# Modulated Mamba-2 block followed by a thresholded softmax mixture of experts

A Trainium2 kernel in Tile, and a series of changes to it. Each change is traced through the code, then its result is given.

The kernel walks over blocks of 512 tokens, each cut into four chunks of 128, and runs them through normalization, input projection, causal convolution, a chunked state-space scan, output projection and a gated expert layer. Each stage is a Python generator, and a heap of virtual times decides the order in which the stages are traced; Tile derives the semaphores from that traced order. `take` and `give` hand out the eight PSUM banks, each a one-slot tag, with a cap per use from `MOST`. Decay sums are computed with heads on partitions, turned to token-major in `tok_major`, and spread to all partitions through a DRAM tile into `wide`. TensorE does projections, transposes and chunk products, while ScalarE, VectorE and GpSimd share the elementwise work.

## The inputs

The reference program's inputs, by name, type and shape:

~~~text
L0_attn_hidden_states: float32 [8, 2048, 256]
L0_attn_W_in: float32 [256, 1288]
L0_attn_conv_w: float32 [768, 4]
L0_attn_conv_b: float32 [768]
L0_attn_dt_bias: float32 [8]
L0_attn_A_log: float32 [8]
L0_attn_D: float32 [8]
L0_attn_norm_w: float32 [512]
L0_attn_W_out: float32 [512, 256]
L0_ffn_gate_w: float32 [256, 8]
L0_ffn_gate_b: float32 [8]
L0_ffn_expert_w: float32 [8, 256, 256]
L0_ffn_expert_b: float32 [8, 256]
L0_c: float32 [8, 256]
L0_wmod: float32 [256, 1536]
~~~

## The kernel

This version passes the check below.

~~~python
import heapq
from contextlib import ExitStack
import concourse.bass as bass
import concourse.tile as tile
from concourse import mybir
from concourse.bass import ts
from concourse.masks import make_identity, make_upper_triangular
from concourse._compat import with_exitstack
F32 = mybir.dt.float32
AF = mybir.ActivationFunctionType
ALU = mybir.AluOpType
AX = mybir.AxisListType
P = 128
D_STATE = 128
D_CONV = 4
HEADDIM = 64
THRESHOLD = 0.1
EPS = 1e-5
GATE_MIN = 0.25
@with_exitstack
def kernel_body(
    ctx: ExitStack,
    tc: tile.TileContext,
    x: bass.AP,
    w_in: bass.AP,
    conv_w: bass.AP,
    conv_b: bass.AP,
    dt_bias: bass.AP,
    a_log: bass.AP,
    d_skip: bass.AP,
    norm_w: bass.AP,
    w_out: bass.AP,
    gate_w: bass.AP,
    gate_b: bass.AP,
    expert_w: bass.AP,
    expert_b: bass.AP,
    cond: bass.AP,
    wmod: bass.AP,
    out: bass.AP,
):
    nc = tc.nc
    B, L, DM = x.shape
    NPROJ = w_in.shape[1]
    DI = w_out.shape[0]
    NH = dt_bias.shape[0]
    NE = gate_w.shape[1]
    CD = conv_w.shape[0]
    KD = DM // P
    MI = DI // P
    MC = CD // P
    MB, MCC = MI, MI + 1
    T = 512
    NC = T // P
    NSB = L // T
    HALO = D_CONV - 1
    QD = P // NC
    assert NH <= QD and NH == 2 * MI and D_STATE == P and L % T == 0 and DI == NH * HEADDIM and DI <= 512 and CD == DI + 2 * P
    n_names = [0]
    def new(pool, shape, tag, bufs=None):
        n_names[0] += 1
        kw = {} if bufs is None else {"bufs": bufs}
        return pool.tile(shape, F32, tag=tag, name=f"{tag}_{n_names[0]}", **kw)
    const = ctx.enter_context(tc.tile_pool(name="const", bufs=1))
    psum = ctx.enter_context(tc.tile_pool(name="psum", bufs=1, space=bass.MemoryType.PSUM))
    N_BANKS = 8
    MOST = {"ex": 3, "pj": 2, "y": 2, "m": 4}
    ident = new(const, [P, P], "ident")
    make_identity(nc, ident)
    masks = new(const, [P, 2, P], "masks")
    ones, upper = masks[:, 0, :], masks[:, 1, :]
    nc.gpsimd.memset(ones, 1.0)
    make_upper_triangular(nc, upper, val=1.0, diag=True)
    neg_half = new(const, [P, NC], "neg_half")
    nc.gpsimd.memset(neg_half, -0.5)
    io = ctx.enter_context(tc.tile_pool(name="io", bufs=5))
    pb = ctx.enter_context(tc.tile_pool(name="per_batch", bufs=2))
    blk = ctx.enter_context(tc.tile_pool(name="block", bufs=2))
    chk = ctx.enter_context(tc.tile_pool(name="chunk", bufs=2))
    sml = ctx.enter_context(tc.tile_pool(name="small", bufs=2))
    dram = ctx.enter_context(tc.tile_pool(name="dram", bufs=2, space=bass.MemoryType.DRAM))
    order = [(b, s) for b in range(B) for s in range(NSB)]
    def load(b, s):
        xt = new(io, [P, NC, DM], "xt")
        nc.sync.dma_start(out=xt, in_=x[b, ts(s, T), :].rearrange("(c p) d -> p c d", p=P))
        return xt
    def columns(dst, src, first, count):
        nc.sync.dma_start(
            out=dst, in_=src[:, first : first + count].rearrange("(k p) n -> p k n", p=P)
        )
    cond_sb = new(sml, [B, DM], "cond_sb", bufs=1)
    nc.scalar.dma_start(out=cond_sb, in_=cond)
    nc.scalar.activation(cond_sb, cond_sb, AF.Silu)
    wpp = [new(blk, [P, KD, T], "ht1") for _ in range(2)]
    w_in_sb = new(const, [P, KD, NPROJ], "w_in_sb")
    wgate = new(const, [P, KD, 2, DM], "wgate")
    wo_n = new(const, [P, MI, DM], "wo_n")
    we_sb = new(const, [P, KD, NE, DM], "we_sb")
    conv_w_sb = new(const, [P, MC, D_CONV], "conv_w_sb")
    conv_b_sb = new(const, [P, MC], "conv_b_sb")
    norm_sb = new(const, [P, MI], "norm_sb")
    gate_w_sb = new(const, [P, KD, QD], "gate_w_sb")
    nc.gpsimd.memset(gate_w_sb, 0.0)
    d_ch = new(const, [P, MI], "d_ch")
    eb_sb = new(const, [P, NC, DM], "eb_sb")
    nc.gpsimd.memset(eb_sb, 0.0)
    heads = {name: new(const, [P, 1], name) for name in ("dt_bias", "a_log")}
    for t in heads.values():
        nc.gpsimd.memset(t, 0.0)
    heads["gate_b"] = new(const, [P, NE], "gate_b")
    w_dt = new(const, [P, KD, QD], "w_dt")
    nc.gpsimd.memset(w_dt, 0.0)
    a_neg = new(const, [P, 1], "a_neg")
    first_x = new(io, [P, NC, DM], "xt")
    for c in range(NC):
        nc.sync.dma_start(out=first_x[:, c, :], in_=x[0, ts(c, P), :])
    columns(wpp[0], wmod, 0, 2 * DM)
    columns(w_in_sb[:, :, DI:], w_in, DI, NPROJ - DI)
    with nc.allow_non_contiguous_dma(reason="small vectors, an element or a few per partition"):
        nc.sync.dma_start(out=conv_w_sb, in_=conv_w.rearrange("(m p) k -> p m k", p=P))
        nc.sync.dma_start(out=conv_b_sb, in_=conv_b.rearrange("(m p) -> p m", p=P))
        columns(w_in_sb[:, :, :DI], w_in, 0, DI)
        for name, v in (("dt_bias", dt_bias), ("a_log", a_log)):
            for c in range(NC):
                nc.sync.dma_start(
                    out=heads[name][c * QD : c * QD + NH, :], in_=v.unsqueeze(1)
                )
        for q in range(2):
            nc.sync.dma_start(
                out=d_ch[ts(q, HEADDIM), :],
                in_=d_skip.rearrange("(m q) -> q m", q=2)[q].partition_broadcast(HEADDIM),
            )
        second_x = load(*order[1])
        nc.sync.dma_start(out=norm_sb, in_=norm_w.rearrange("(m p) -> p m", p=P))
        nc.sync.dma_start(out=wo_n, in_=w_out.rearrange("(m p) o -> p m o", p=P))
        for g, part in enumerate((2, 5)):
            columns(wgate[:, :, g, :], wmod, part * DM, DM)
        columns(wpp[1], wmod, 3 * DM, 2 * DM)
        nc.sync.dma_start(
            out=gate_w_sb[:, :, :NE], in_=gate_w.rearrange("(k p) e -> p k e", p=P)
        )
    nc.sync.dma_start(out=heads["gate_b"], in_=gate_b.partition_broadcast(P))
    def expert_weights():
        for c in range(NC):
            nc.sync.dma_start(out=eb_sb[c * QD : c * QD + NE, c, :], in_=expert_b)
        for e in range(NE):
            nc.sync.dma_start(
                out=we_sb[:, :, e, :], in_=expert_w[e].rearrange("(k p) o -> p k o", p=P)
            )
            yield 2.0
    def head_weights():
        nc.gpsimd.tensor_copy(w_dt[:, :, :NH], w_in_sb[:, :, DI + CD : NPROJ])
        nc.scalar.activation(a_neg, heads["a_log"], AF.Exp)
        nc.gpsimd.tensor_scalar(a_neg, a_neg, -1.0, None, ALU.mult)
        yield
    events, clock, n_events = [], [0.0], [0]
    def at(time, stage):
        heapq.heappush(events, (time, n_events[0], stage))
        n_events[0] += 1
    def after(delay, stage):
        at(clock[0] + delay, stage)
    def run():
        while events:
            clock[0], _, stage = heapq.heappop(events)
            delay = next(stage, None)
            if delay is not None:
                after(delay, stage)
    free_at, holder = [-1e9 + i for i in range(N_BANKS)], [None] * N_BANKS
    bank_of = {}
    def take(use, count=1):
        while True:
            now = clock[0]
            idle = sorted((t, i) for i, t in enumerate(free_at) if t <= now)
            held = sum(h == use and t > now for h, t in zip(holder, free_at))
            if len(idle) >= count and held + count <= MOST[use]:
                break
            yield 0.2
        got = []
        for _, i in idle[:count]:
            free_at[i], holder[i] = 1e9, use
            got.append(new(psum, [P, 512], f"bank{i}"))
            bank_of[got[-1].tensor.name] = i
        return got[0] if count == 1 else got
    def give(ps):
        free_at[bank_of.pop(ps.tensor.name)] = clock[0] + READ_TIME
    def until(d, *steps):
        while any(step not in d for step in steps):
            yield 0.2
    info = [{} for _ in order]
    gated, carry = {}, {}
    def per_head(t):
        return t.unsqueeze(2).to_broadcast([P, NH, HEADDIM])
    def by_head(t):
        return t.rearrange("p (h d) -> p h d", d=HEADDIM)
    def over(t):
        return t.unsqueeze(2).to_broadcast([P, NC, NE])
    def fetch(n):
        info[n]["x"] = (first_x, second_x)[n] if n < 2 else load(*order[n])
        yield
    mod_pp = new(const, [P, 4, KD, B], "mod_pp")
    ct = new(const, [P, KD, B], "ct")
    def condition():
        for k in range(KD):
            ps = yield from take("m")
            nc.tensor.transpose(ps[:, :B], cond_sb[:, ts(k, P)], ident[:B, :B])
            nc.scalar.copy(ct[:, k, :], ps[:, :B])
            give(ps)
        yield from modulation(0, 30.0)
    def warm():
        ps = yield from take("m")
        yield 40.9
        for _ in range(WARM):
            nc.tensor.matmul(ps[:, :P], ones, upper, start=True, stop=True)
        give(ps)
    def modulation(half, later=1.0):
        ps = yield from take("m")
        for n in range(2):
            for d in range(KD):
                for k in range(KD):
                    nc.tensor.matmul(
                        ps[:, ts(n * KD + d, B)], wpp[half][:, k, n * DM + d * P :][:, :P],
                        ct[:, k, :], start=(k == 0), stop=(k == KD - 1),
                    )
        yield later
        for n in range(2):
            nc.vector.tensor_scalar(
                mod_pp[:, 2 * half + n], ps[:, ts(n, KD * B)].rearrange("p (d b) -> p d b", b=B),
                float(n), None, ALU.add,
            )
        give(ps)
    def output_weights():
        for m in range(MI):
            nc.gpsimd.tensor_scalar(
                wo_n[:, m, :], wo_n[:, m, :], norm_sb[:, m : m + 1], None, ALU.mult
            )
        yield
    def batch_gates(b):
        rows = new(pb, [P, KD, P], "rows", bufs=1)
        nc.vector.tensor_copy(rows, ct[:, :, b : b + 1].to_broadcast([P, KD, P]))
        yield 1.0
        ps = yield from take("m")
        for k in range(KD):
            nc.tensor.matmul(
                ps, rows[:, k, :], wgate[:, k].rearrange("p g n -> p (g n)"),
                start=(k == 0), stop=(k == KD - 1),
            )
        yield 2.5
        sign = new(pb, [P, 2 * DM], "sign", bufs=1)
        gates = new(pb, [P, 2, DM], "gates")
        gf = gates.rearrange("p g n -> p (g n)")
        nc.vector.tensor_scalar(sign, ps, 0.0, 2.0, ALU.is_ge, ALU.mult)
        nc.vector.tensor_scalar(gf, ps, -1.0, None, ALU.mult)
        nc.vector.scalar_tensor_tensor(gf, ps, GATE_MIN, gf, ALU.max, ALU.max)
        nc.vector.scalar_tensor_tensor(gf, sign, -1.0, gf, ALU.add, ALU.mult)
        give(ps)
        yield 3.0
        wo = new(pb, [P, MI, DM], "wo")
        nc.gpsimd.tensor_mul(wo, wo_n, gates[:, 0:1, :].to_broadcast([P, MI, DM]))
        gated[b] = wo, gates[:, 1:2, :]
    def inv_sqrt(res, src, scale):
        n = res.shape[1]
        nc.gpsimd.tensor_scalar(res, src, scale, EPS, ALU.mult, ALU.add)
        nc.gpsimd.tensor_tensor(res, res, neg_half[:, :n], ALU.pow)
    def statistics(src, mv, c):
        stats = new(sml, [P, 6], "stats")
        nc.vector.bn_stats(stats, src[:, c, :])
        nc.vector.bn_aggr(mv[:, c, :], stats)
    def modulated(src, mv, b, half, keep):
        rstd = new(sml, [P, NC], "rstd")
        inv_sqrt(rstd, mv[:, :, 1], 1.0)
        yield 3.0
        shift = new(sml, [P, NC], "shift")
        nc.vector.scalar_tensor_tensor(shift, mv[:, :, 0], -1.0, rstd, ALU.mult, ALU.mult)
        yield 1.5
        xn = new(blk, [P, NC, DM], "xn", bufs=1)
        for c in range(NC):
            nc.scalar.activation(
                xn[:, c, :], src[:, c, :], AF.Identity,
                bias=shift[:, c : c + 1], scale=rstd[:, c : c + 1],
            )
            yield 0.6
        yield 6.0
        ht = new(blk, [P, KD, T], f"ht{half}", bufs=1 + half)
        for d in range(KD):
            ps = yield from take("m")
            for c in range(NC):
                nc.tensor.transpose(ps[:, ts(c, P)], xn[:, c, ts(d, P)], ident)
            yield 1.0
            nc.scalar.activation(
                ht[:, d, :], ps, AF.Identity,
                bias=mod_pp[:, 2 * half, d, b : b + 1],
                scale=mod_pp[:, 2 * half + 1, d, b : b + 1],
            )
            give(ps)
            yield 0.8
        yield 1.0
        keep["ht", half] = ht
    def first_norm(n):
        b, s = order[n]
        d = info[n]
        yield from until(d, "x")
        mv = new(sml, [P, NC, 2], "mv0")
        for c in range(NC):
            statistics(d["x"], mv, c)
            yield 0.6
        yield from modulated(d["x"], mv, b, 0, d)
    def conv(n, m, ps):
        acc = info[n]["xbc"][:, m, :]
        nc.scalar.activation(
            acc, ps, AF.Identity,
            bias=conv_b_sb[:, m : m + 1], scale=conv_w_sb[:, m, HALO : HALO + 1],
        )
        nc.scalar.copy(info[n]["halo"][:, m, :], ps[:, T - HALO :])
        yield 1.1
        for k in range(HALO):
            ahead = HALO - k
            nc.vector.scalar_tensor_tensor(
                acc[:, ahead:], ps[:, : T - ahead], conv_w_sb[:, m, k : k + 1], acc[:, ahead:],
                ALU.mult, ALU.add,
            )
            if k == HALO - 1:
                give(ps)
                info[n]["conv", m] = True
            yield 0.75
    def conv_ahead(n):
        if order[n][1] == 0:
            return
        halo = info[n - 1]["halo"]
        def taps(k):
            return conv_w_sb[:, :, k : k + 1].to_broadcast([P, MC, HALO - k])
        fix = info[n]["fix"] = new(blk, [P, MC, HALO], "fix")
        nc.gpsimd.tensor_mul(fix, halo, taps(0))
        for k in range(1, HALO):
            part = new(sml, [P, MC, HALO], "fix_part")[:, :, : HALO - k]
            nc.gpsimd.tensor_mul(part, halo[:, :, k:], taps(k))
            nc.gpsimd.tensor_add(fix[:, :, : HALO - k], fix[:, :, : HALO - k], part)
            yield 0.8
        info[n]["fixed"] = True
    def project_xbc(n):
        d = info[n]
        yield from until(d, ("ht", 0))
        ht = d["ht", 0]
        after(5.0, conv_ahead(n))
        d["halo"] = new(blk, [P, MC, HALO], "halo")
        d["xbc"] = new(blk, [P, MC, T], "xbc")
        for m in range(MC):
            ps = yield from take("pj")
            for k in range(KD):
                nc.tensor.matmul(
                    ps, w_in_sb[:, k, DI + m * P : DI + (m + 1) * P], ht[:, k, :],
                    start=(k == 0), stop=(k == KD - 1),
                )
            after(2.0, conv(n, m, ps))
            if m == 0:
                after(1.9, steps_of_time(n))
            yield XBC_STEP
    def silu_xbc(n):
        d = info[n]
        yield from until(d, *(("conv", m) for m in range(MC)))
        xbc = d["xbc"]
        if order[n][1] > 0:
            yield from until(d, "fixed")
            nc.vector.tensor_add(xbc[:, :, :HALO], xbc[:, :, :HALO], info[n]["fix"])
            yield 0.4
        for m in range(0, MC, 2):
            nc.scalar.activation(xbc[:, m : m + 2, :], xbc[:, m : m + 2, :], AF.Silu)
            yield 2.0
        d["xbc_silu"] = True
    def silu_z(n, m, ps):
        nc.scalar.activation(info[n]["zs"][:, m, :], ps, AF.Silu)
        info[n]["z_silu", m] = True
        give(ps)
        yield
    def project_z(n):
        d = info[n]
        yield from until(d, "xbc")
        ht = d["ht", 0]
        d["zs"] = new(blk, [P, MI, T], "zs")
        for m in range(MI):
            ps = yield from take("pj")
            for k in range(KD):
                nc.tensor.matmul(
                    ps, w_in_sb[:, k, ts(m, P)], ht[:, k, :],
                    start=(k == 0), stop=(k == KD - 1),
                )
            after(2.2, silu_z(n, m, ps))
            yield Z_STEP
    def steps_of_time(n):
        d = info[n]
        ht = d["ht", 0]
        dt_ps = yield from take("m")
        for k in range(KD):
            for c in range(NC):
                nc.tensor.matmul(
                    dt_ps[ts(c, QD), :P], w_dt[:, k, :], ht[:, k, ts(c, P)],
                    start=(k == 0), stop=(k == KD - 1), skip_group_check=True,
                )
        yield 1.0
        dtv = new(sml, [P, P], "dtv", bufs=1)
        e = new(sml, [P, P], "sp_e", bufs=1)
        u = new(sml, [P, P], "sp_u", bufs=1)
        ln = new(sml, [P, P], "sp_l", bufs=1)
        dt = new(sml, [P, P], "dt", bufs=1)
        nc.vector.tensor_scalar(dtv, dt_ps[:, :P], heads["dt_bias"], None, ALU.add)
        give(dt_ps)
        nc.vector.scalar_tensor_tensor(e, dtv, -1.0, dtv, ALU.mult, ALU.min)
        yield 0.6
        nc.scalar.activation(e, e, AF.Exp)
        yield 0.5
        nc.vector.tensor_scalar(u, e, 1.0, None, ALU.add)
        yield 0.3
        nc.scalar.activation(ln, u, AF.Ln)
        yield 1.8
        nc.vector.scalar_tensor_tensor(u, u, 1.0, e, ALU.subtract, ALU.subtract)
        nc.vector.scalar_tensor_tensor(dt, dtv, 0.0, ln, ALU.max, ALU.add)
        nc.vector.tensor_sub(dt, dt, u)
        cs = new(sml, [P, P], "cs", bufs=1)
        nc.vector.tensor_scalar(u, dt, a_neg, None, ALU.mult)
        nc.vector.tensor_tensor_scan(cs, ones, u, 0.0, ALU.mult, ALU.add)
        yield 4.0
        d["cs_d"] = new(dram, [P, P], "cs_d")
        nc.sync.dma_start(out=d["cs_d"], in_=cs)
        nc.scalar.activation(e, cs, AF.Exp, bias=cs[:, P - 1 : P], scale=-1.0)
        yield 7.0
        t_ps = yield from take("m")
        for i, t in enumerate((dt, cs, e)):
            nc.tensor.transpose(t_ps[:, ts(i, P)], t, ident)
        yield 1.0
        tok_major = d["tok"] = new(sml, [P, 3, NC, NH], "tok_major", bufs=3)
        turned = t_ps[:, : 3 * P].rearrange("p (n c q) -> p n c q", n=3, q=QD)
        nc.vector.tensor_copy(tok_major, turned[:, :, :, :NH])
        give(t_ps)
    def spread(n, c):
        yield from until(info[n], "cs_d")
        wide = info[n]["wide", c] = new(chk, [P, NH, P], "wide")
        nc.sync.dma_start(
            out=wide, in_=info[n]["cs_d"][c * QD : c * QD + NH, :].partition_broadcast(P)
        )
        yield
    def within(n, c):
        d = info[n]
        yield from until(d, "tok", ("wide", c))
        xbc, tok_major, wide = d["xbc"], d["tok"], d["wide", c]
        tok = ts(c, P)
        bt, ct_ = xbc[:, MB, tok], xbc[:, MCC, tok]
        w = new(chk, [P, NH, P], "w", bufs=3)
        for h in range(NH):
            nc.scalar.activation(
                w[:, h, :], wide[:, h, :], AF.Relu, bias=tok_major[:, 1, c, h : h + 1], scale=-1.0
            )
            if h % 4 == 3:
                yield 1.6
        yield from until(d, "xbc_silu")
        x_ps, b_ps = yield from take("m", 2)
        for m in range(MI):
            nc.tensor.transpose(x_ps[:, ts(m, P)], xbc[:, m, tok], ident)
        nc.tensor.transpose(b_ps[:, :P], bt, ident)
        nc.tensor.matmul(b_ps[:, P : 2 * P], bt, ct_, start=True, stop=True)
        nc.scalar.activation(wide, wide, AF.Exp)
        nc.scalar.activation(w, w, AF.Exp, scale=-1.0)
        yield 1.2
        xdt = new(chk, [P, DI], "xdt", bufs=3)
        nc.vector.tensor_tensor(
            by_head(xdt), by_head(x_ps[:, :DI]), per_head(tok_major[:, 0, c, :]), ALU.mult
        )
        both = new(chk, [P, 2, P], "both")
        nc.vector.tensor_mul(both, b_ps[:, : 2 * P].rearrange("p (n i) -> p n i", n=2), masks)
        bm, sm = both[:, 0, :], both[:, 1, :]
        give(x_ps)
        give(b_ps)
        last = s_of(n) == NSB - 1 and c == NC - 1
        yield 1.0
        if not last:
            xdec = new(chk, [P, DI], "xdec", bufs=1)
            nc.gpsimd.tensor_tensor(
                by_head(xdec), by_head(xdt), per_head(tok_major[:, 2, c, :]), ALU.mult
            )
        yield 0.6
        nc.vector.tensor_tensor(w, w, sm[:, None, :].to_broadcast([P, NH, P]), ALU.mult)
        yield 1.8
        cw = new(chk, [P, NH, P], "cw", bufs=3)
        nc.gpsimd.tensor_tensor(cw, wide, ct_[:, None, :].to_broadcast([P, NH, P]), ALU.mult)
        yield 2.0
        if c > 0:
            yield from until(d, ("state", c - 1))
        elif s_of(n) > 0:
            yield from until(info[n - 1], ("state", NC - 1))
        yield 3.5
        state = carry.get("state") if (s_of(n), c) != (0, 0) else None
        if not last:
            st_ps = yield from take("m")
            nc.tensor.matmul(st_ps[:, :DI], bm, xdec, start=True, stop=True)
            behind = new(blk, [P, DI], "state", bufs=4)
            if state is not None:
                nc.gpsimd.tensor_tensor(
                    by_head(behind), by_head(state), per_head(wide[:, :, P - 1]), ALU.mult
                )
            carry["state"] = behind
        d["state", c] = True
        d["parts", c] = [(xdt, w)] if state is None else [(xdt, w), (state, cw)]
        yield 1.5
        if not last:
            if state is None:
                nc.vector.tensor_copy(behind, st_ps[:, :DI])
            else:
                nc.vector.tensor_add(behind, st_ps[:, :DI], behind)
            give(st_ps)
        if c % 2:
            yield 1.5
            yield from outputs(n, c - 1)
    def outputs(n, first):
        d = info[n]
        xbc, g = d["xbc"], d["zs"]
        pair = yield from take("y", 2)
        for j, y_ps in enumerate(pair):
            parts = d["parts", first + j]
            for i, (lhs, rhs) in enumerate(parts):
                for h in range(NH):
                    m, q = divmod(h, 2)
                    nc.tensor.matmul(
                        y_ps[ts(q, HEADDIM), ts(m, P)], lhs[:, ts(h, HEADDIM)], rhs[:, h, :],
                        start=(i == 0 and m == 0), stop=(i == len(parts) - 1),
                        skip_group_check=True,
                    )
        yield from until(d, *(("z_silu", m) for m in range(MI)))
        for j, y_ps in enumerate(pair):
            c = first + j
            tok = ts(c, P)
            yield 1.4
            y = y_ps.rearrange("p (m t) -> p m t", m=MI)
            for m in range(MI):
                nc.vector.scalar_tensor_tensor(
                    y[:, m, :], xbc[:, m, tok], d_ch[:, m : m + 1], y[:, m, :],
                    ALU.mult, ALU.add,
                )
            nc.vector.tensor_tensor(g[:, :, tok], y, g[:, :, tok], ALU.mult)
            give(y_ps)
            yield 1.8
            if c == 0:
                d["sqs"] = new(sml, [P, NC, P], "sqs", bufs=1)
            sq = new(chk, [P, MI, P], "sq", bufs=1)
            nc.scalar.activation(sq, g[:, :, tok], AF.Square)
            yield 0.8
            nc.gpsimd.tensor_add(sq[:, 0:2, :], sq[:, 0:2, :], sq[:, 2:4, :])
            nc.gpsimd.tensor_add(d["sqs"][:, c, :], sq[:, 0, :], sq[:, 1, :])
            d["y", c] = True
    def s_of(n):
        return order[n][1]
    def output(n):
        b, s = order[n]
        d = info[n]
        yield from until(d, *(("y", c) for c in range(NC)))
        wo = gated[b][0]
        yield 5.0
        s_ps = yield from take("m")
        for c in range(NC):
            nc.tensor.transpose(s_ps[:, ts(c, P)], d["sqs"][:, c, :], ident)
        yield 1.2
        ms = new(sml, [P, NC], "ms")
        nc.vector.tensor_reduce(ms, s_ps.rearrange("p (c t) -> p c t", c=NC), AX.X, ALU.add)
        give(s_ps)
        yield 0.9
        rs = new(sml, [P, NC], "rs")
        inv_sqrt(rs, ms, 1.0 / DI)
        yield 1.0
        d["mv"] = new(sml, [P, NC, 2], "mv1")
        for c in range(NC):
            o_ps = yield from take("m")
            for m in range(MI):
                nc.tensor.matmul(
                    o_ps[:, :DM], d["zs"][:, m, ts(c, P)], wo[:, m, :],
                    start=(m == 0), stop=(m == MI - 1),
                )
            after(2.2, residual(n, c, o_ps, rs))
            yield OUT_STEP
    def residual(n, c, o_ps, rs):
        x1 = info[n]["x"]
        nc.vector.scalar_tensor_tensor(
            x1[:, c, :], o_ps[:, :DM], rs[:, c : c + 1], x1[:, c, :], ALU.mult, ALU.add
        )
        give(o_ps)
        statistics(x1, info[n]["mv"], c)
        info[n]["x1", c] = True
        yield
    def gate_weights(n):
        b, s = order[n]
        d = info[n]
        yield from until(d, *(("x1", c) for c in range(NC)))
        yield from modulated(d["x"], d["mv"], b, 1, d)
        ht = d["ht", 1]
        yield 4.0
        lg_ps = yield from take("m")
        for k in range(KD):
            for c in range(NC):
                nc.tensor.matmul(
                    lg_ps[ts(c, QD), :P], gate_w_sb[:, k, :], ht[:, k, ts(c, P)],
                    start=(k == 0), stop=(k == KD - 1), skip_group_check=True,
                )
        yield 1.2
        head = new(sml, [P, P], "head", bufs=1)
        nc.scalar.copy(head, lg_ps[:, :P])
        yield 3.5
        nc.tensor.transpose(lg_ps[:, P : 2 * P], head, ident)
        yield 1.0
        lg = new(sml, [P, NC, NE], "lg")
        red = new(sml, [P, NC], "red")
        wsum = new(sml, [P, NC], "wsum")
        nc.vector.tensor_add(
            lg,
            lg_ps[:, P : 2 * P].rearrange("p (c q) -> p c q", q=QD)[:, :, :NE],
            heads["gate_b"][:, None, :].to_broadcast([P, NC, NE]),
        )
        give(lg_ps)
        nc.vector.tensor_reduce(red, lg, AX.X, ALU.max)
        nc.vector.tensor_sub(lg, lg, over(red))
        yield 1.5
        nc.scalar.activation(lg, lg, AF.Exp)
        yield 1.2
        nc.vector.tensor_reduce(red, lg, AX.X, ALU.add)
        nc.vector.reciprocal(red, red)
        nc.vector.tensor_mul(lg, lg, over(red))
        wt = d["wt"] = new(sml, [P, NC, QD], "wt")
        nc.gpsimd.memset(wt[:, :, NE:], 0.0)
        w = wt[:, :, :NE]
        nc.vector.scalar_tensor_tensor(w, lg, THRESHOLD, lg, ALU.is_ge, ALU.mult)
        nc.vector.tensor_reduce(wsum, w, AX.X, ALU.add)
        nc.vector.scalar_tensor_tensor(wsum, wsum, 0.0, wsum, ALU.is_equal, ALU.add)
        nc.vector.reciprocal(wsum, wsum)
        nc.vector.tensor_mul(w, w, over(wsum))
        yield 8.0
        wt_ps = yield from take("m")
        nc.tensor.transpose(wt_ps[:, :P], wt.rearrange("p c q -> p (c q)"), ident)
        yield 1.0
        d["wtt"] = new(sml, [P, P], "wtt")
        nc.scalar.copy(d["wtt"], wt_ps[:, :P])
        give(wt_ps)
    def weighted(n, c, e, ps, res):
        wt = info[n]["wt"]
        per = 512 // DM
        for q in range(per):
            nc.vector.scalar_tensor_tensor(
                res, ps[:, ts(q, DM)], wt[:, c, e + q : e + q + 1], res, ALU.mult, ALU.add
            )
            if q == per - 1:
                give(ps)
            yield 0.5
        if e + per == NE:
            b, s = order[n]
            nc.gpsimd.tensor_mul(res, res, gated[b][1][:, 0, :])
            x1 = info[n]["x"]
            nc.gpsimd.tensor_add(x1[:, c, :], x1[:, c, :], res)
            if c == NC - 1:
                yield 1.5
                nc.sync.dma_start(
                    out=out[b, ts(s, T), :].rearrange("(c p) d -> p c d", p=P), in_=x1
                )
    def experts(n):
        d = info[n]
        yield from until(d, "wtt")
        ht, wtt = d["ht", 1], d["wtt"]
        per = 512 // DM
        res = new(blk, [P, NC, DM], "res")
        half = P // 2
        pair = yield from take("m", 2)
        for j in range(2):
            for q, b_ps in enumerate(pair):
                rows = ts(q, half)
                nc.tensor.matmul(
                    b_ps[:, ts(j, DM)], wtt[rows, :], eb_sb[rows, 2 * q + j, :],
                    start=True, stop=True,
                )
        yield 1.2
        for q, b_ps in enumerate(pair):
            nc.scalar.copy(res[:, 2 * q : 2 * q + 2, :].rearrange("p c o -> p (c o)"), b_ps)
            give(b_ps)
            yield 0.6
        for c in range(NC):
            for e in range(0, NE, per):
                ps = yield from take("ex")
                for k in range(KD):
                    nc.tensor.matmul(
                        ps, ht[:, k, ts(c, P)],
                        we_sb[:, k, e : e + per, :].rearrange("p e o -> p (e o)"),
                        start=(k == 0), stop=(k == KD - 1),
                    )
                after(2.2, weighted(n, c, e, ps, res[:, c, :]))
                yield PERIOD / NC / (NE // per)
    READ_TIME = 4.5
    WARM = 15
    PERIOD, XBC_STEP, Z_STEP, OUT_STEP = 70.0, 6.0, 3.5, 4.4
    STARTS = (
        (fetch, -20.0), (first_norm, -9.0), (project_xbc, 11.5), (project_z, 42.0),
        (silu_xbc, 47.5), (output, 128.0), (gate_weights, 156.0), (experts, 198.0),
    )
    at(-30.0, condition())
    at(-30.0, warm())
    at(12.0, head_weights())
    at(60.0, expert_weights())
    at(20.0, output_weights())
    at(30.0, modulation(1))
    for n in range(len(order)):
        start = n * PERIOD
        for stage, delay in STARTS:
            at(start + delay, stage(n))
        if order[n][1] == 0:
            at(start + 40.0, batch_gates(order[n][0]))
        for c in range(NC):
            at(start + c * PERIOD / NC + 44.0, spread(n, c))
            at(start + c * PERIOD / NC + 54.0, within(n, c))
    run()
_INS = [
    "L0_attn_hidden_states", "L0_attn_W_in", "L0_attn_conv_w", "L0_attn_conv_b",
    "L0_attn_dt_bias", "L0_attn_A_log", "L0_attn_D", "L0_attn_norm_w", "L0_attn_W_out",
    "L0_ffn_gate_w", "L0_ffn_gate_b", "L0_ffn_expert_w", "L0_ffn_expert_b", "L0_c", "L0_wmod",
]
def kernel(**inputs):
    import numpy as _np
    import concourse.bacc as _bacc
    import concourse.tile as _tile
    from concourse import mybir as _mybir
    from concourse.bass_utils import run_bass_kernel_spmd as _run
    nc = _bacc.Bacc("TRN2", target_bir_lowering=False, num_devices=1)
    arrays, args = {}, []
    for name in _INS:
        a = _np.ascontiguousarray(inputs[name])
        arrays[f"in_{name}_dram"] = a
        args.append(
            nc.dram_tensor(
                f"in_{name}_dram", a.shape, _mybir.dt.from_np(a.dtype), kind="ExternalInput"
            ).ap()
        )
    shape = inputs[_INS[0]].shape
    args.append(nc.dram_tensor("out_0_dram", shape, F32, kind="ExternalOutput").ap())
    with _tile.TileContext(nc) as tc:
        kernel_body(tc, *args)
    r = _run(nc, [arrays], core_ids=[0])
    return r.results[0]["out_0_dram"]
~~~

## The check

Each version is built for the chip and then run in the instruction-level simulator with its race detector on. The run must end, and the outputs must be finite and agree with the reference within bounds. A version can fail by a data race (a PSUM bank conflict among them), a semaphore race, a deadlock, NaN or inf, wrong values, a read of memory that it has not written, or a refusal by the build. The simulator fills memory that was never written with NaN and refuses most reads of bytes that still belong to an earlier tile. Tile gives a tile its slot at its first write; tiles of one tag take their slots in the order in which the code first writes them, while other ready work may be reordered; a deadlock over slots is found when the kernel is built.

## Change 1, to the kernel above

~~~diff
--- before.py
+++ after.py
@@ -109,11 +109,9 @@
     heads["gate_b"] = new(const, [P, NE], "gate_b")
     w_dt = new(const, [P, KD, QD], "w_dt")
     nc.gpsimd.memset(w_dt, 0.0)
-    a_neg = new(const, [P, 1], "a_neg")
-    first_x = new(io, [P, NC, DM], "xt")
-    for c in range(NC):
-        nc.sync.dma_start(out=first_x[:, c, :], in_=x[0, ts(c, P), :])
+    a_pos = new(const, [P, 1], "a_pos")
     columns(wpp[0], wmod, 0, 2 * DM)
+    first_x = load(0, 0)
     columns(w_in_sb[:, :, DI:], w_in, DI, NPROJ - DI)
     with nc.allow_non_contiguous_dma(reason="small vectors, an element or a few per partition"):
         nc.sync.dma_start(out=conv_w_sb, in_=conv_w.rearrange("(m p) k -> p m k", p=P))
@@ -149,8 +147,7 @@
             yield 2.0
     def head_weights():
         nc.gpsimd.tensor_copy(w_dt[:, :, :NH], w_in_sb[:, :, DI + CD : NPROJ])
-        nc.scalar.activation(a_neg, heads["a_log"], AF.Exp)
-        nc.gpsimd.tensor_scalar(a_neg, a_neg, -1.0, None, ALU.mult)
+        nc.scalar.activation(a_pos, heads["a_log"], AF.Exp)
         yield
     events, clock, n_events = [], [0.0], [0]
     def at(time, stage):
@@ -202,16 +199,10 @@
         for k in range(KD):
             ps = yield from take("m")
             nc.tensor.transpose(ps[:, :B], cond_sb[:, ts(k, P)], ident[:B, :B])
-            nc.scalar.copy(ct[:, k, :], ps[:, :B])
+            nc.vector.tensor_copy(ct[:, k, :], ps[:, :B])
             give(ps)
-        yield from modulation(0, 30.0)
-    def warm():
-        ps = yield from take("m")
-        yield 40.9
-        for _ in range(WARM):
-            nc.tensor.matmul(ps[:, :P], ones, upper, start=True, stop=True)
-        give(ps)
-    def modulation(half, later=1.0):
+        yield from modulation(0)
+    def modulation(half):
         ps = yield from take("m")
         for n in range(2):
             for d in range(KD):
@@ -220,7 +211,6 @@
                         ps[:, ts(n * KD + d, B)], wpp[half][:, k, n * DM + d * P :][:, :P],
                         ct[:, k, :], start=(k == 0), stop=(k == KD - 1),
                     )
-        yield later
         for n in range(2):
             nc.vector.tensor_scalar(
                 mod_pp[:, 2 * half + n], ps[:, ts(n, KD * B)].rearrange("p (d b) -> p d b", b=B),
@@ -414,12 +404,14 @@
         nc.vector.scalar_tensor_tensor(dt, dtv, 0.0, ln, ALU.max, ALU.add)
         nc.vector.tensor_sub(dt, dt, u)
         cs = new(sml, [P, P], "cs", bufs=1)
-        nc.vector.tensor_scalar(u, dt, a_neg, None, ALU.mult)
+        nc.vector.tensor_scalar(u, dt, a_pos, None, ALU.mult)
         nc.vector.tensor_tensor_scan(cs, ones, u, 0.0, ALU.mult, ALU.add)
+        whole = new(sml, [P, 1], "whole")
+        nc.vector.tensor_scalar(whole, cs[:, P - 1 : P], -1.0, None, ALU.mult)
         yield 4.0
         d["cs_d"] = new(dram, [P, P], "cs_d")
         nc.sync.dma_start(out=d["cs_d"], in_=cs)
-        nc.scalar.activation(e, cs, AF.Exp, bias=cs[:, P - 1 : P], scale=-1.0)
+        nc.scalar.activation(e, cs, AF.Exp, bias=whole)
         yield 7.0
         t_ps = yield from take("m")
         for i, t in enumerate((dt, cs, e)):
@@ -427,7 +419,10 @@
         yield 1.0
         tok_major = d["tok"] = new(sml, [P, 3, NC, NH], "tok_major", bufs=3)
         turned = t_ps[:, : 3 * P].rearrange("p (n c q) -> p n c q", n=3, q=QD)
-        nc.vector.tensor_copy(tok_major, turned[:, :, :, :NH])
+        for i, sign in enumerate((1.0, -1.0, 1.0)):
+            nc.vector.tensor_scalar(
+                tok_major[:, i], turned[:, i, :, :NH], sign, None, ALU.mult
+            )
         give(t_ps)
     def spread(n, c):
         yield from until(info[n], "cs_d")
@@ -445,7 +440,7 @@
         w = new(chk, [P, NH, P], "w", bufs=3)
         for h in range(NH):
             nc.scalar.activation(
-                w[:, h, :], wide[:, h, :], AF.Relu, bias=tok_major[:, 1, c, h : h + 1], scale=-1.0
+                w[:, h, :], wide[:, h, :], AF.Relu, bias=tok_major[:, 1, c, h : h + 1]
             )
             if h % 4 == 3:
                 yield 1.6
@@ -455,16 +450,17 @@
             nc.tensor.transpose(x_ps[:, ts(m, P)], xbc[:, m, tok], ident)
         nc.tensor.transpose(b_ps[:, :P], bt, ident)
         nc.tensor.matmul(b_ps[:, P : 2 * P], bt, ct_, start=True, stop=True)
-        nc.scalar.activation(wide, wide, AF.Exp)
+        nc.scalar.activation(wide, wide, AF.Exp, scale=-1.0)
         nc.scalar.activation(w, w, AF.Exp, scale=-1.0)
         yield 1.2
         xdt = new(chk, [P, DI], "xdt", bufs=3)
         nc.vector.tensor_tensor(
             by_head(xdt), by_head(x_ps[:, :DI]), per_head(tok_major[:, 0, c, :]), ALU.mult
         )
-        both = new(chk, [P, 2, P], "both")
-        nc.vector.tensor_mul(both, b_ps[:, : 2 * P].rearrange("p (n i) -> p n i", n=2), masks)
-        bm, sm = both[:, 0, :], both[:, 1, :]
+        sm = new(chk, [P, P], "sm")
+        nc.vector.tensor_mul(sm, b_ps[:, P : 2 * P], upper)
+        bm = new(chk, [P, P], "bm")
+        nc.vector.tensor_copy(bm, b_ps[:, :P])
         give(x_ps)
         give(b_ps)
         last = s_of(n) == NSB - 1 and c == NC - 1
@@ -685,14 +681,12 @@
                 after(2.2, weighted(n, c, e, ps, res[:, c, :]))
                 yield PERIOD / NC / (NE // per)
     READ_TIME = 4.5
-    WARM = 15
     PERIOD, XBC_STEP, Z_STEP, OUT_STEP = 70.0, 6.0, 3.5, 4.4
     STARTS = (
         (fetch, -20.0), (first_norm, -9.0), (project_xbc, 11.5), (project_z, 42.0),
         (silu_xbc, 47.5), (output, 128.0), (gate_weights, 156.0), (experts, 198.0),
     )
     at(-30.0, condition())
-    at(-30.0, warm())
     at(12.0, head_weights())
     at(60.0, expert_weights())
     at(20.0, output_weights())
~~~

The change makes the decay cumulative sum positive through `a_pos` and moves the signs to its readers, splits `both` into `sm` and `bm`, removes the warm-up matmuls and reorders some startup work. Two things are to be checked: whether every exponent built from `cs`, `whole`, `tok_major` and `wide` keeps its earlier value, and whether `mod_pp` is written before `modulated` reads it.

Write c for the positive sum that the scan now makes from `a_pos`; the earlier `cs` was -c. The earlier `e` had exponent -cs + cs_last = c - c_last. Now `bias=whole` adds -c_last to c. Plane 1 of `tok_major` is multiplied by -1.0 and holds -c_j, and `wide` holds c_i. The Relu argument was c_i - c_j and is still c_i + (-c_j). `nc.scalar.activation(wide, wide, AF.Exp, scale=-1.0)` gives exp(-c_i), the old exp(cs_i), and `wide[:, :, P - 1]` gives the state its old factor. Every exponent keeps its value. `sm` and `bm` are the two products of `both`, the second having been multiplied by ones.

`condition` starts at -30.0. Its two transposes take banks 0 and 1 and `modulation(0)` takes bank 2, three of the four that "m" allows. No `yield` of its own remains, so planes 0 and 1 of `mod_pp` are written in the trace at -30.0. `first_norm` starts at -9.0 and passes 16.3 units of yields, so it reads them at 7.3. The write is traced first and Tile makes the read wait.

Verdict: it passes the check.

Result: the version passed the check.

## Change 2, on top of change 1

~~~diff
--- before.py
+++ after.py
@@ -66,10 +66,10 @@
     MOST = {"ex": 3, "pj": 2, "y": 2, "m": 4}
     ident = new(const, [P, P], "ident")
     make_identity(nc, ident)
-    masks = new(const, [P, 2, P], "masks")
-    ones, upper = masks[:, 0, :], masks[:, 1, :]
+    upper = new(const, [P, P], "upper")
+    make_upper_triangular(nc, upper, val=1.0, diag=True)
+    ones = new(const, [P, P], "ones")
     nc.gpsimd.memset(ones, 1.0)
-    make_upper_triangular(nc, upper, val=1.0, diag=True)
     neg_half = new(const, [P, NC], "neg_half")
     nc.gpsimd.memset(neg_half, -0.5)
     io = ctx.enter_context(tc.tile_pool(name="io", bufs=5))
@@ -351,13 +351,20 @@
             yield from until(d, "fixed")
             nc.vector.tensor_add(xbc[:, :, :HALO], xbc[:, :, :HALO], info[n]["fix"])
             yield 0.4
-        for m in range(0, MC, 2):
-            nc.scalar.activation(xbc[:, m : m + 2, :], xbc[:, m : m + 2, :], AF.Silu)
-            yield 2.0
+        first = nc.scalar.activation(xbc, xbc, AF.Silu)
+        yield 1.0
         d["xbc_silu"] = True
-    def silu_z(n, m, ps):
-        nc.scalar.activation(info[n]["zs"][:, m, :], ps, AF.Silu)
-        info[n]["z_silu", m] = True
+        yield from until(d, *(("z", m) for m in range(MI)))
+        second = nc.scalar.activation(d["zs"], d["zs"], AF.Silu)
+        tc.add_manual_dep(
+            second.ins, first.ins.name,
+            mybir.DependencyInfo(mybir.DependencyClass.NoSync, mybir.DependencyReason.DATA),
+            reason="one table for both",
+        )
+        d["z_silu"] = True
+    def copy_z(n, m, ps):
+        nc.scalar.copy(info[n]["zs"][:, m, :], ps)
+        info[n]["z", m] = True
         give(ps)
         yield
     def project_z(n):
@@ -372,7 +379,7 @@
                     ps, w_in_sb[:, k, ts(m, P)], ht[:, k, :],
                     start=(k == 0), stop=(k == KD - 1),
                 )
-            after(2.2, silu_z(n, m, ps))
+            after(2.2, copy_z(n, m, ps))
             yield Z_STEP
     def steps_of_time(n):
         d = info[n]
@@ -419,10 +426,7 @@
         yield 1.0
         tok_major = d["tok"] = new(sml, [P, 3, NC, NH], "tok_major", bufs=3)
         turned = t_ps[:, : 3 * P].rearrange("p (n c q) -> p n c q", n=3, q=QD)
-        for i, sign in enumerate((1.0, -1.0, 1.0)):
-            nc.vector.tensor_scalar(
-                tok_major[:, i], turned[:, i, :, :NH], sign, None, ALU.mult
-            )
+        nc.vector.tensor_copy(tok_major, turned[:, :, :, :NH])
         give(t_ps)
     def spread(n, c):
         yield from until(info[n], "cs_d")
@@ -440,7 +444,7 @@
         w = new(chk, [P, NH, P], "w", bufs=3)
         for h in range(NH):
             nc.scalar.activation(
-                w[:, h, :], wide[:, h, :], AF.Relu, bias=tok_major[:, 1, c, h : h + 1]
+                w[:, h, :], wide[:, h, :], AF.Exp, bias=tok_major[:, 1, c, h : h + 1], scale=-1.0
             )
             if h % 4 == 3:
                 yield 1.6
@@ -451,7 +455,6 @@
         nc.tensor.transpose(b_ps[:, :P], bt, ident)
         nc.tensor.matmul(b_ps[:, P : 2 * P], bt, ct_, start=True, stop=True)
         nc.scalar.activation(wide, wide, AF.Exp, scale=-1.0)
-        nc.scalar.activation(w, w, AF.Exp, scale=-1.0)
         yield 1.2
         xdt = new(chk, [P, DI], "xdt", bufs=3)
         nc.vector.tensor_tensor(
@@ -471,7 +474,9 @@
                 by_head(xdec), by_head(xdt), per_head(tok_major[:, 2, c, :]), ALU.mult
             )
         yield 0.6
-        nc.vector.tensor_tensor(w, w, sm[:, None, :].to_broadcast([P, NH, P]), ALU.mult)
+        nc.vector.scalar_tensor_tensor(
+            w, w, 1.0, sm[:, None, :].to_broadcast([P, NH, P]), ALU.min, ALU.mult
+        )
         yield 1.8
         cw = new(chk, [P, NH, P], "cw", bufs=3)
         nc.gpsimd.tensor_tensor(cw, wide, ct_[:, None, :].to_broadcast([P, NH, P]), ALU.mult)
@@ -517,7 +522,7 @@
                         start=(i == 0 and m == 0), stop=(i == len(parts) - 1),
                         skip_group_check=True,
                     )
-        yield from until(d, *(("z_silu", m) for m in range(MI)))
+        yield from until(d, "z_silu")
         for j, y_ps in enumerate(pair):
             c = first + j
             tok = ts(c, P)
@@ -683,7 +688,7 @@
     READ_TIME = 4.5
     PERIOD, XBC_STEP, Z_STEP, OUT_STEP = 70.0, 6.0, 3.5, 4.4
     STARTS = (
-        (fetch, -20.0), (first_norm, -9.0), (project_xbc, 11.5), (project_z, 42.0),
+        (fetch, -20.0), (first_norm, -9.0), (project_xbc, 11.5), (project_z, 38.0),
         (silu_xbc, 47.5), (output, 128.0), (gate_weights, 156.0), (experts, 198.0),
     )
     at(-30.0, condition())
~~~

The change batches the Silu calls behind a manual dependency, copies `tok_major` without signs, replaces Relu and Exp on `w` with one Exp and a later clamp, and separates `upper` from `ones`. Two things are to be checked: whether the clamp at 1.0 leaves every masked entry of `w` finite before the multiply by `sm`, and whether `scale=-1.0` with the `tok_major` bias yields the decay exponent.

In this version c, the sum in `cs`, is positive and grows along the chunk, since softplus and `a_pos` are positive. `tok_major[:, 1]` now holds +c_j and `wide` holds c_i, so the ScalarE instruction writes exp(c_j - c_i) for all 128 by 128 pairs. Where i < j, which `sm` masks with zero, the exponent is positive and sums up to 127 steps of `dt` times `a_pos`. An fp32 exponential is infinite above about 88.72. At a zero pre-activation `dt` is ln 2, so a head with `a_pos` of 2 gains 1.39 a token and crosses that at a distance of 64 tokens. The Relu that held these entries at zero is gone, and `ALU.min` runs on VectorE only after the activation has produced the infinities from `wide[:, h, :]`.

For i >= j, `scale=-1.0` with this bias gives c_j - c_i <= 0, the right decay exponent, so the second place holds. In arithmetic the minimum with 1.0 and the zero in `sm` would remove the infinities; the check rejects them where they arise.

Verdict: it produces NaN or inf.

Result: the version produced NaN or inf.

~~~text
NonfiniteError: dt.float32@wide_66_309_set+768:[[1024, 128], [1, 128]]_acted has 1481 nonfinite elements, 9.039306640625%
~~~

## Change 3, on top of change 1

~~~diff
--- before.py
+++ after.py
@@ -66,10 +66,10 @@
     MOST = {"ex": 3, "pj": 2, "y": 2, "m": 4}
     ident = new(const, [P, P], "ident")
     make_identity(nc, ident)
-    masks = new(const, [P, 2, P], "masks")
-    ones, upper = masks[:, 0, :], masks[:, 1, :]
+    upper = new(const, [P, P], "upper")
+    make_upper_triangular(nc, upper, val=1.0, diag=True)
+    ones = new(const, [P, P], "ones")
     nc.gpsimd.memset(ones, 1.0)
-    make_upper_triangular(nc, upper, val=1.0, diag=True)
     neg_half = new(const, [P, NC], "neg_half")
     nc.gpsimd.memset(neg_half, -0.5)
     io = ctx.enter_context(tc.tile_pool(name="io", bufs=5))
@@ -110,8 +110,10 @@
     w_dt = new(const, [P, KD, QD], "w_dt")
     nc.gpsimd.memset(w_dt, 0.0)
     a_pos = new(const, [P, 1], "a_pos")
+    first_x = new(io, [P, NC, DM], "xt")
+    for c in range(NC):
+        nc.sync.dma_start(out=first_x[:, c, :], in_=x[0, ts(c, P), :])
     columns(wpp[0], wmod, 0, 2 * DM)
-    first_x = load(0, 0)
     columns(w_in_sb[:, :, DI:], w_in, DI, NPROJ - DI)
     with nc.allow_non_contiguous_dma(reason="small vectors, an element or a few per partition"):
         nc.sync.dma_start(out=conv_w_sb, in_=conv_w.rearrange("(m p) k -> p m k", p=P))
@@ -199,10 +201,16 @@
         for k in range(KD):
             ps = yield from take("m")
             nc.tensor.transpose(ps[:, :B], cond_sb[:, ts(k, P)], ident[:B, :B])
-            nc.vector.tensor_copy(ct[:, k, :], ps[:, :B])
+            nc.scalar.copy(ct[:, k, :], ps[:, :B])
             give(ps)
-        yield from modulation(0)
-    def modulation(half):
+        yield from modulation(0, 30.0)
+    def warm():
+        ps = yield from take("m")
+        yield 40.9
+        for _ in range(WARM):
+            nc.tensor.matmul(ps[:, :P], ones, upper, start=True, stop=True)
+        give(ps)
+    def modulation(half, later=1.0):
         ps = yield from take("m")
         for n in range(2):
             for d in range(KD):
@@ -211,6 +219,7 @@
                         ps[:, ts(n * KD + d, B)], wpp[half][:, k, n * DM + d * P :][:, :P],
                         ct[:, k, :], start=(k == 0), stop=(k == KD - 1),
                     )
+        yield later
         for n in range(2):
             nc.vector.tensor_scalar(
                 mod_pp[:, 2 * half + n], ps[:, ts(n, KD * B)].rearrange("p (d b) -> p d b", b=B),
@@ -681,12 +690,14 @@
                 after(2.2, weighted(n, c, e, ps, res[:, c, :]))
                 yield PERIOD / NC / (NE // per)
     READ_TIME = 4.5
+    WARM = 15
     PERIOD, XBC_STEP, Z_STEP, OUT_STEP = 70.0, 6.0, 3.5, 4.4
     STARTS = (
         (fetch, -20.0), (first_norm, -9.0), (project_xbc, 11.5), (project_z, 42.0),
         (silu_xbc, 47.5), (output, 128.0), (gate_weights, 156.0), (experts, 198.0),
     )
     at(-30.0, condition())
+    at(-30.0, warm())
     at(12.0, head_weights())
     at(60.0, expert_weights())
     at(20.0, output_weights())
~~~

The change gives `upper` and `ones` separate tiles, splits the first `xt` load by chunk ahead of `wpp[0]`, restores the `warm` matmuls, moves the `ct` copy to ScalarE and delays the `mod_pp` writes. Two things are to be checked: whether `modulation(0, 30.0)` writes `mod_pp` before `modulated` reads it, and whether the bank `warm` holds stays untouched by other stages until `give`.

`condition` runs at -30.0: the two transposes use banks 0 and 1, `modulation(0, 30.0)` takes bank 2 and traces its matmuls, and `yield later` moves the two `tensor_scalar` writes of `mod_pp` to 0.0. Bank 2 stays marked 1e9 until then. `first_norm` of block 0 starts at -9.0 and yields 2.4 for the statistics, 3.0, 1.5, 2.4 for `xn`, 6.0, then 1.0 after the transposes. Its activation reads `mod_pp` at 7.3, behind the writes in traced order, so Tile orders write before read.

`warm` was pushed after `condition`, also at -30.0. It finds three "m" banks held, 0 and 1 until -25.5 and 2 open, and 3 + 1 meets the cap of 4, so it gets bank 3. `free_at[3]` is 1e9 and `idle` admits only `t <= now`, so no stage can be handed bank 3 before `give` at 10.9. `first_norm` takes bank 4 at 6.3. The 15 matmuls each use `start=True, stop=True`, read the finished `ones` and `upper` tiles, and their sums have no reader.

Verdict: it passes the check.

Result: the version passed the check.

## Change 4, on top of change 1

~~~diff
--- before.py
+++ after.py
@@ -66,10 +66,10 @@
     MOST = {"ex": 3, "pj": 2, "y": 2, "m": 4}
     ident = new(const, [P, P], "ident")
     make_identity(nc, ident)
-    masks = new(const, [P, 2, P], "masks")
-    ones, upper = masks[:, 0, :], masks[:, 1, :]
+    upper = new(const, [P, P], "upper")
+    make_upper_triangular(nc, upper, val=1.0, diag=True)
+    ones = new(const, [P, P], "ones")
     nc.gpsimd.memset(ones, 1.0)
-    make_upper_triangular(nc, upper, val=1.0, diag=True)
     neg_half = new(const, [P, NC], "neg_half")
     nc.gpsimd.memset(neg_half, -0.5)
     io = ctx.enter_context(tc.tile_pool(name="io", bufs=5))
@@ -351,13 +351,20 @@
             yield from until(d, "fixed")
             nc.vector.tensor_add(xbc[:, :, :HALO], xbc[:, :, :HALO], info[n]["fix"])
             yield 0.4
-        for m in range(0, MC, 2):
-            nc.scalar.activation(xbc[:, m : m + 2, :], xbc[:, m : m + 2, :], AF.Silu)
-            yield 2.0
+        first = nc.scalar.activation(xbc, xbc, AF.Silu)
+        yield 1.0
         d["xbc_silu"] = True
-    def silu_z(n, m, ps):
-        nc.scalar.activation(info[n]["zs"][:, m, :], ps, AF.Silu)
-        info[n]["z_silu", m] = True
+        yield from until(d, *(("z", m) for m in range(MI)))
+        second = nc.scalar.activation(d["zs"], d["zs"], AF.Silu)
+        tc.add_manual_dep(
+            second.ins, first.ins.name,
+            mybir.DependencyInfo(mybir.DependencyClass.NoSync, mybir.DependencyReason.DATA),
+            reason="one table for both",
+        )
+        d["z_silu"] = True
+    def copy_z(n, m, ps):
+        nc.scalar.copy(info[n]["zs"][:, m, :], ps)
+        info[n]["z", m] = True
         give(ps)
         yield
     def project_z(n):
@@ -372,7 +379,7 @@
                     ps, w_in_sb[:, k, ts(m, P)], ht[:, k, :],
                     start=(k == 0), stop=(k == KD - 1),
                 )
-            after(2.2, silu_z(n, m, ps))
+            after(2.2, copy_z(n, m, ps))
             yield Z_STEP
     def steps_of_time(n):
         d = info[n]
@@ -440,7 +447,7 @@
         w = new(chk, [P, NH, P], "w", bufs=3)
         for h in range(NH):
             nc.scalar.activation(
-                w[:, h, :], wide[:, h, :], AF.Relu, bias=tok_major[:, 1, c, h : h + 1]
+                w[:, h, :], wide[:, h, :], AF.Exp, bias=tok_major[:, 1, c, h : h + 1], scale=-1.0
             )
             if h % 4 == 3:
                 yield 1.6
@@ -451,7 +458,6 @@
         nc.tensor.transpose(b_ps[:, :P], bt, ident)
         nc.tensor.matmul(b_ps[:, P : 2 * P], bt, ct_, start=True, stop=True)
         nc.scalar.activation(wide, wide, AF.Exp, scale=-1.0)
-        nc.scalar.activation(w, w, AF.Exp, scale=-1.0)
         yield 1.2
         xdt = new(chk, [P, DI], "xdt", bufs=3)
         nc.vector.tensor_tensor(
@@ -471,7 +477,9 @@
                 by_head(xdec), by_head(xdt), per_head(tok_major[:, 2, c, :]), ALU.mult
             )
         yield 0.6
-        nc.vector.tensor_tensor(w, w, sm[:, None, :].to_broadcast([P, NH, P]), ALU.mult)
+        nc.vector.scalar_tensor_tensor(
+            w, w, 1.0, sm[:, None, :].to_broadcast([P, NH, P]), ALU.min, ALU.mult
+        )
         yield 1.8
         cw = new(chk, [P, NH, P], "cw", bufs=3)
         nc.gpsimd.tensor_tensor(cw, wide, ct_[:, None, :].to_broadcast([P, NH, P]), ALU.mult)
@@ -517,7 +525,7 @@
                         start=(i == 0 and m == 0), stop=(i == len(parts) - 1),
                         skip_group_check=True,
                     )
-        yield from until(d, *(("z_silu", m) for m in range(MI)))
+        yield from until(d, "z_silu")
         for j, y_ps in enumerate(pair):
             c = first + j
             tok = ts(c, P)
@@ -683,7 +691,7 @@
     READ_TIME = 4.5
     PERIOD, XBC_STEP, Z_STEP, OUT_STEP = 70.0, 6.0, 3.5, 4.4
     STARTS = (
-        (fetch, -20.0), (first_norm, -9.0), (project_xbc, 11.5), (project_z, 42.0),
+        (fetch, -20.0), (first_norm, -9.0), (project_xbc, 11.5), (project_z, 38.0),
         (silu_xbc, 47.5), (output, 128.0), (gate_weights, 156.0), (experts, 198.0),
     )
     at(-30.0, condition())
~~~

The change batches the Silu calls behind a manual dependency, replaces Relu and Exp on `w` with one Exp at `scale=-1.0` and a later clamp, and separates `upper` from `ones`. Two things are to be checked: whether the sign stored in `tok_major[:, 1]` combines with `scale=-1.0` into the decay exponent, and whether the clamp keeps masked entries of `w` finite before `sm` multiplies them.

The version it starts from sums positive steps, so `wide` holds c_i, and its three-sign loop writes `tok_major[:, 1]` as -c_j. That loop is untouched by the diff. By the Trainium skill, page "ScalarE: Activation LUTs", an activation computes func(scale * in + bias). With `scale=-1.0` and this bias the new instruction writes exp(-c_i - c_j). The decay from token j to token i is exp(-(c_i - c_j)), so each entry is too small by the factor exp(-2 c_j). On the diagonal the decay must be 1; with a step of 0.69 a token, c_j is 6.9 at the tenth token and the diagonal entry is about 1e-6.

The exponent -(c_i + c_j) is never positive, so all of `w`, masked entries included, is finite and at most 1. `ALU.min` with 1.0 therefore changes nothing, and `sm` zeroes the masked half cleanly. The clamp holds, but the surviving entries are wrong. They reach `d["parts", c]` as the right operand of the matmuls in `outputs`, so the contribution within each chunk comes out too small and the output is finite but wrong.

Verdict: it gives wrong values.

Result: the version gave wrong values.

~~~text
output 0 (8, 2048, 256): relative error 1.310e-01 (under 2e-2 is asked for); farthest at (5, 1938, 243): -0.1883503496646881 for -1.6048544645309448
~~~

## Change 5, on top of change 1

~~~diff
--- before.py
+++ after.py
@@ -351,13 +351,20 @@
             yield from until(d, "fixed")
             nc.vector.tensor_add(xbc[:, :, :HALO], xbc[:, :, :HALO], info[n]["fix"])
             yield 0.4
-        for m in range(0, MC, 2):
-            nc.scalar.activation(xbc[:, m : m + 2, :], xbc[:, m : m + 2, :], AF.Silu)
-            yield 2.0
+        first = nc.scalar.activation(xbc, xbc, AF.Silu)
+        yield 1.0
         d["xbc_silu"] = True
-    def silu_z(n, m, ps):
-        nc.scalar.activation(info[n]["zs"][:, m, :], ps, AF.Silu)
-        info[n]["z_silu", m] = True
+        yield from until(d, *(("z", m) for m in range(MI)))
+        second = nc.scalar.activation(d["zs"], d["zs"], AF.Silu)
+        tc.add_manual_dep(
+            second.ins, first.ins.name,
+            mybir.DependencyInfo(mybir.DependencyClass.NoSync, mybir.DependencyReason.DATA),
+            reason="one table for both",
+        )
+        d["z_silu"] = True
+    def copy_z(n, m, ps):
+        nc.scalar.copy(info[n]["zs"][:, m, :], ps)
+        info[n]["z", m] = True
         give(ps)
         yield
     def project_z(n):
@@ -372,7 +379,7 @@
                     ps, w_in_sb[:, k, ts(m, P)], ht[:, k, :],
                     start=(k == 0), stop=(k == KD - 1),
                 )
-            after(2.2, silu_z(n, m, ps))
+            after(2.2, copy_z(n, m, ps))
             yield Z_STEP
     def steps_of_time(n):
         d = info[n]
@@ -517,7 +524,7 @@
                         start=(i == 0 and m == 0), stop=(i == len(parts) - 1),
                         skip_group_check=True,
                     )
-        yield from until(d, *(("z_silu", m) for m in range(MI)))
+        yield from until(d, "z_silu")
         for j, y_ps in enumerate(pair):
             c = first + j
             tok = ts(c, P)
@@ -683,7 +690,7 @@
     READ_TIME = 4.5
     PERIOD, XBC_STEP, Z_STEP, OUT_STEP = 70.0, 6.0, 3.5, 4.4
     STARTS = (
-        (fetch, -20.0), (first_norm, -9.0), (project_xbc, 11.5), (project_z, 42.0),
+        (fetch, -20.0), (first_norm, -9.0), (project_xbc, 11.5), (project_z, 38.0),
         (silu_xbc, 47.5), (output, 128.0), (gate_weights, 156.0), (experts, 198.0),
     )
     at(-30.0, condition())
~~~

The change copies the z projection raw into `zs`, applies one Silu to all of `xbc` and one to all of `zs` with a manual dependency between them, and starts `project_z` earlier. Two things are to be checked: whether `outputs` reads `zs` only after the Silu that follows all `copy_z` writes, and whether the `add_manual_dep` edge agrees with every other ordering of `first` and `second`.

`copy_z` writes one plane of `zs` for each of the four `m` and sets `("z", m)` after tracing the copy. `silu_xbc` waits for all four flags before it traces `second` over the whole of `zs` in place, and only then sets `d["z_silu"]`. `outputs` passes `until(d, "z_silu")` before tracing the multiply that reads `g[:, :, tok]`. Traced order is therefore four copies, Silu, reads, and Tile makes each wait on the one before. A copy followed by Silu gives the value that Silu on the PSUM bank gave.

`first` reads and writes `xbc`, whose inputs are the `conv` instructions and `fix`. `second` reads and writes `zs`, whose inputs are the copies of the projection. Neither tile feeds the other, so no data order opposes an edge between the two, and the edge puts `second` behind `first`, the order in which they are traced, so it closes no circle. Both run on ScalarE, a strict FIFO queue by the Trainium skill, page "PSUM — Partial Sum Buffer", so the `NoSync` class needs no semaphore. Starting `project_z` at 38.0 makes it compete earlier with `project_xbc` for "pj" banks, but it still waits for `"xbc"`, both stay under the cap of 2, and neither `conv` nor `copy_z` waits for the other before its `give`.

Verdict: it passes the check.

Result: the version passed the check.
